# A change to a kernel

A Trainium2 kernel in raw Bass. Each change is traced through the code before it is run; then its result is given, and at the end why.

## The inputs

The reference program's inputs, by name, type and shape:

~~~text
x: float32 [128, 32, 128]
itok_B_0_8: int32 [128]
itok_B_0_2: int32 [128]
L0_cond_W1: float32 [10, 128, 32]
L0_cond_b1: float32 [10, 32]
L0_cond_W2: float32 [10, 32, 128]
L0_cond_b2: float32 [10, 128]
L0_cond_gamma: float32 [10, 128]
L0_cond_beta: float32 [10, 128]
L0_ffn_w_gate: float32 [512, 128]
L0_ffn_w_up: float32 [512, 128]
L0_ffn_w_down: float32 [128, 512]
L1_cond_wi: float32 [5, 128, 512]
L1_cond_wo: float32 [5, 512, 128]
L1_cond_swi: float32 [2, 128, 512]
L1_cond_swo: float32 [2, 512, 128]
L1_cond_g1: float32 [384, 128]
L1_cond_g2: float32 [128, 3]
L1_ffn_ln1_g: float32 [128]
L1_ffn_ln1_b: float32 [128]
L1_ffn_w_qkv: float32 [128, 384]
L1_ffn_b_qkv: float32 [384]
L1_ffn_w_o: float32 [128, 128]
L1_ffn_b_o: float32 [128]
L1_ffn_ln2_g: float32 [128]
L1_ffn_ln2_b: float32 [128]
L1_ffn_gate_w: float32 [128, 8]
L1_ffn_gate_b: float32 [8]
L1_ffn_W1: float32 [8, 128, 512]
L1_ffn_b1: float32 [8, 512]
L1_ffn_W2: float32 [8, 512, 128]
L1_ffn_b2: float32 [8, 128]
~~~

## The kernel

This version passes the check below. Parts that the changes do not touch are left out, as marked.

~~~python
from collections import namedtuple
from contextlib import ExitStack
import numpy as np
import concourse.bass as bass
from concourse import mybir
F32 = mybir.dt.float32
F32R = mybir.dt.float32r
BF16 = mybir.dt.bfloat16
I32 = mybir.dt.int32
ALU = mybir.AluOpType
ACT = mybir.ActivationFunctionType
AX = mybir.AxisListType.X
P = 128
B, S, D = 128, 32, 128
T = B * S
LANG, AD = 10, 32
LA = LANG * AD
INNER = 512
TYPES, NSH = 5, 2
H, DK = 16, 8
E = 8
FF = 512
KF = FF // P
SB = 4
NB = S // SB
W = SB * D
BT = P // S
TT = (B + TYPES * (BT - 1)) // BT
# ... lines 29 to 34 left out
AT = (2 * AB * SB * P - E * (P - 1)) // P
AT -= AT % XR
EB = ET - AT
ROWS = E * T + E * P
RW = D + 2
ZW = 8 * RW
RB = 3
TAG = 2
# ... lines 43 to 45 left out
B_SWI = 2 * TYPES * KF
# ... lines 47 to 50 left out
MAGIC = 1.5 * 2.0 ** 23
OFF = -1.0e30
EPS = 1e-5
HG = H // 4
GW = D // HG
NT = T // P
LO = 32
# ... lines 58 to 60 left out
def adaln_ffn_moe_kernel(nc, a, out):
    ctx = ExitStack()
    def sb(name, shape, dt=F32, stack=None):
        return (stack or ctx).enter_context(nc.sbuf_tensor(name, shape, dt))
    def pb(name, shape, dt=F32, stack=None):
        return (stack or ctx).enter_context(nc.psum_tensor(name, shape, dt))
    def sem(name, stack=None):
        if name in kept:
            return kept[name]
        handle = sems[-1].enter_context(nc.semaphore(name))
        numbers.append(handle.num)
        return handle
    def reuse_semaphores():
        nc.all_engine_barrier(sems_to_clear=range(min(numbers), max(numbers) + 1))
        sems.pop().close()
        sems.append(ctx.enter_context(ExitStack()))
        numbers.clear()
    with ctx:
        kept = {"b_sent": ctx.enter_context(nc.semaphore("b_sent"))}
        sems, numbers = [ctx.enter_context(ExitStack())], []
        x1t = sb("x1t", [P, S, D])
        ident = sb("ident", [P, P])
        tri = sb("tri", [P, P])
        ones = sb("ones", [P, P])
        hmask = sb("hmask", [P, HG])
        low_part = sb("low_part", [P, 1])
        type_slot = sb("type_slot", [P, S], I32)
        type_of_tile = sb("type_of_tile", [1, TT], I32)
# ... lines 89 to 91 left out
        x1_dram = nc.dram_tensor("x1_dram", (T, D), F32, kind="Internal").ap()
        xs_dram = nc.dram_tensor("xs_dram", (TT * P, D), F32, kind="Internal").ap()
        eo_dram = nc.dram_tensor("eo_dram", (TT * P, D), F32, kind="Internal").ap()
        v_dram = nc.dram_tensor("v_dram", (T, D), F32, kind="Internal").ap()
        rows_dram = nc.dram_tensor("rows_dram", (ROWS, RW), F32, kind="Internal").ap()
# ... lines 97 to 122 left out
        base = sb("p_base", [P, E])
# ... lines 124 to 129 left out
        b1, b2, ln2 = sb("b1", [E * KF, P]), sb("b2", [P, E * D]), sb("ln2", [P, 2])
        bT = sb("p_bT", [P, E * KF])
        cws = sb("cws", [P, NSH * KF, 2, D], F32R)
        cwo = sb("cwo", [P, NSH * KF, D])
        with ExitStack() as cond:
            cwt = sb("cwt", [P, B_SWI, D], stack=cond)
# ... lines 136 to 139 left out
            prep = Prepared(*(rowT, spread, tile_of, none, half, vs, x10, wraw, wgm, lng, lnb, bcol, bqk, bkm, bvr, bv, quad, wo,
                      bo, g1, g2, gT, gw, gwm, gbias, gb2, c, wide, base, trash, part, idt, trib, oneb, run, trashi, bT))
            with ExitStack() as layer0:
                x1 = sb("x1", [P, S, D], stack=layer0)
                w1 = sb("w1a", [P, LA], stack=layer0)
                w2 = sb("w2a", [P, 3, D], stack=layer0)
                bias1 = sb("bias1", [P, LA], F32R, layer0)
                tab = sb("tab", [P, 3, D], F32R, layer0)
                lang1h = sb("lang1h", [P, B], F32R, layer0)
                gb = sb("gb", [P, 2, D], stack=layer0)
                wgq = sb("wgq", [P, INNER], BF16, layer0)
                wuq = sb("wuq", [P, INNER], BF16, layer0)
                wdq = sb("wdq", [P, KF, D], BF16, layer0)
                wsc = sb("wsc", [P, 4], stack=layer0)
                KT = [(0, P), (P, P), (2 * P, LA - 2 * P)]
# ... lines 155 to 164 stand in the diff
        biases = (b1, b2, ln2, sb("w2", [P, E * FF]), sb("w1", [P, E * FF]))
        layer_one(nc, a, sb, pb, sem, ident, ones, hmask, type_slot, x1t, eo_dram, v_dram, rows_dram, y_dram,
                  cws, cwo, prep, expert_of_tile, row_of_tile, row_low, row_high, biases)
        combine(nc, sb, sem, x1t, y_dram, out)
# ... lines 169 to 173 left out
def rolled(eng, step, tiles, unroll, drain, tail=1, head=1):
# ... lines 175 to 180 left out
    for t in range(tiles - tail * unroll, tiles + drain):
        step(t // unroll, t, t % unroll)
def behind(n, t, c, lag, unroll):
# ... lines 184 to 341 stand in the diff
    with ExitStack() as st:
        slots_cleared = sem("slots_cleared", st)
        xT = sb("l_xT", [P, 2, W], stack=st)
# ... lines 345 to 366 left out
        magic = sb("l_magic", [P, 1], stack=st)
        am2 = sb("l_am2", [P, 2], stack=st)
        sc2 = sb("l_sc2", [P, 2, 2], stack=st)
        sd_made = sem("l_sd_made", st)
# ... lines 371 to 376 left out
        pg = pb("l_pg", [P, INNER], stack=st)
        pu = pb("l_pu", [P, INNER], stack=st)
        pm = pb("l_pm", [P, INNER], stack=st)
        po = pb("l_po", [P, 2, D], stack=st)
        raw_loaded = sem("l_raw_loaded", st)
        sent = sem("b_sent", st)
        x1_stored, wo_loaded = sem("l_x1_stored", st), sem("l_wo_loaded", st)
        names = ("x_turned xT_made z_made hid_made a_made aT_made a_turned y_made stats mv_made ve_made rs_made "
                 "nm_made ng_made nrm_made amx_made sc_made qs_made xq_made xq_turned xqT_made g_prod u_prod g_made m_made "
                 "am_made sc2_made qs2_made mq_made m_turned mqT_made o_made x1_made parted halfed magic_made hid_padded").split()
        s_ = {n: sem("l_" + n, st) for n in names}
        (x_turned, xT_made, z_made, hid_made, a_made, aT_made, a_turned, y_made, stats, mv_made, ve_made, rs_made,
# ... lines 389 to 394 stand in the diff
            return 0 <= p < NP2
        with nc.Block(no_gpsimd_drain=True) as block:
            @block.tensor
            def _(pe):
                turns_free = [None]
                pa_free = [None]
                def turn_x(b):
                    pe.wait_ge(x_loaded[b], 16)
# ... lines 403 to 405 left out
                    for u in range(SB):
                        last = nc.tensor.transpose(turns[:, u, :], x1[:, b * SB + u, :], ident[:])
                    last.then_inc(x_turned, 1)
                    turns_free[0] = (xT_made, b + 1)
# ... lines 410 to 415 stand in the diff
                    nc.tensor.matmul(z[0:m_, :], bias1[:, o:o + m_], lang1h[:, None, :].to_broadcast([P, SB, B]),
# ... lines 417 to 422 stand in the diff
                                     start=True, stop=False)
                    for k in range(NK):
                        last = nc.tensor.matmul(pa[:], w2[:, k, :], hid[:, b % 2, k, :], start=False,
# ... lines 426 to 443 left out
                    turns_free[0] = (xqT_made, b + 1)
                def up(p, n):
# ... lines 446 to 451 stand in the diff
                    nc.tensor.matmul(pu[:], xqT[:, b % 2, c], wuq[:], start=True, stop=True).then_inc(u_prod, 1)
                def turn_inner(p):
                    for n, dst in enumerate((pm, pa)):
# ... lines 455 to 463 left out
                def down(p):
                    pe.wait_ge(mqT_made, 2 * p + 2)
                    after(pe, x1_made, p)
                    for n in range(2):
                        for k in range(KF):
# ... lines 469 to 474 stand in the diff
                    if block_ok(i):
                        up(2 * i, 0)
# ... lines 477 to 494 left out
                    if block_ok(i):
                        up(2 * i + 1, 1)
# ... lines 497 to 502 stand in the diff
                        down(2 * i)
            @block.scalar
            def _(act):
# ... lines 506 to 514 left out
                def sums(b):
# ... lines 516 to 529 left out
                def quantise(p):
# ... lines 531 to 536 left out
                    act.activation(sd[:, p % 2, :], sc2[:, p % 2, :], ACT.Identity, bias=zero[:, 0:1],
                                   scale=wsc[:, 3:4]).then_inc(sd_made, 1)
                def inner_turned(p):
                    for n, src in enumerate((pm, pa)):
                        act.wait_ge(m_turned, 2 * p + n + 1)
# ... lines 542 to 549 stand in the diff
                        gate(2 * i, 0)
                    if block_ok(i + 2):
                        sums(i + 2)
# ... lines 553 to 569 left out
                        inner_turned(2 * i)
                    if block_ok(i + 3):
# ... lines 572 to 578 stand in the diff
                    dve.wait_ge(a_turned, b + 1)
                    after(dve, nm_made, b - 1)
                    nc.vector.tensor_tensor(y[:, b % 2], turns[:], x1[:, b * SB:(b + 1) * SB, :], ALU.add).then_inc(y_made, 1)
# ... lines 582 to 593 left out
                def rows(b):
                    dve.wait_ge(nrm_made, b + 1)
                    nc.vector.tensor_reduce(amx[:], nrm[:, b % 2], AX, ALU.max, apply_absolute_value=True).then_inc(amx_made, 1)
# ... lines 597 to 599 left out
                    nc.vector.reciprocal(qs[:], sc[:]).then_inc(qs_made, 1)
# ... lines 601 to 616 left out
                def scales(p):
                    dve.wait_ge(m_made, 2 * p + 2)
                    nc.vector.tensor_reduce(am2[:], m[:, p % 2], AX, ALU.max, apply_absolute_value=True).then_inc(am_made, 1)
# ... lines 620 to 623 left out
                    nc.vector.reciprocal(qs2[:, p % 2, :], sc2[:, p % 2, :]).then_inc(qs2_made, 1)
                def outer(p):
                    dve.wait_ge(o_made, p + 1)
                    dve.wait_ge(sd_made, p + 1)
                    for n in range(2):
# ... lines 629 to 636 stand in the diff
                    if block_ok(i + 1):
                        rows(i + 1)
                    if block_ok(i + 2):
                        residual(i + 2)
                    if block_ok(i):
# ... lines 642 to 647 stand in the diff
                    if pair_ok(2 * i - 1):
                        outer(2 * i - 1)
# ... lines 650 to 653 left out
            @block.sync
            def _(sp):
                def store(b):
# ... lines 657 to 663 stand in the diff
                                 (prep.g1[:], a["g1"]), (prep.g2[:], a["g2"]), (prep.quad[:], a["quad"]), (prep.wo[:], a["w_o"]),
                                 (prep.bo[:], a["b_o"].to_broadcast([P, D])), (ln2[:], a["ln2c"]), (prep.gw[:], a["gate_w"]),
                                 (prep.gbias[:], a["gate_b"].to_broadcast([P, E])), (prep.c[:], a["rconsts"]),
                                 (prep.trashi[:], a["tags"].rearrange("(c p) t -> p c t", p=P)),
                                 (prep.bcol[:, 0:1], a["b_qkv"][0:1, 0:D].rearrange("o p -> p o")),
                                 (prep.bcol[:, 1:2], a["b_qkv"][0:1, D:2 * D].rearrange("o p -> p o")),
                                 (prep.bvr[:], a["b_qkv"][0:1, 2 * D:3 * D].to_broadcast([P, D])),
                                 (b1[:], a["m_b1"].rearrange("o (m p) -> (o m) p", p=P)),
                                 (b2[:], a["m_b2"].to_broadcast([P, E * D]))):
# ... lines 673 to 678 stand in the diff
            def _(pool):
                def root(b):
# ... lines 681 to 683 left out
                def scale(b):
                    pool.wait_ge(rs_made, b + 1)
                    after(pool, ng_made, b)
                    for u in range(SB):
                        last = pool.tensor_scalar(nm[:, u, :], y[:, b % 2, u, :], mv[:, u, 0:1], rs[:, u:u + 1],
# ... lines 689 to 694 stand in the diff
                    after(pool, xq_made, b - 1)
                    pool.tensor_tensor(nrm[:, b % 2], ng[:], gb[:, 1:2, :].to_broadcast([P, SB, D]), ALU.add)\
                        .then_inc(nrm_made, 1)
                def part(n):
                    c = slice(n * KF, (n + 1) * KF)
                    pool.wait_ge(raw_loaded, 16)
                    pool.tensor_copy(cws[:, c, 0], raw[:, c]).then_inc(parted, 1)
                    pool.wait_ge(parted, 2 * n + 1)
                    pool.tensor_tensor(cws[:, c, 1], raw[:, c], cws[:, c, 0].bitcast(F32), ALU.subtract).then_inc(parted, 1)
# ... lines 704 to 716 stand in the diff
                        scale(i + 2)
                    if pair_ok(2 * i - 2):
# ... lines 719 to 723 left out
                pool.wait_ge(sent, 16 * S)
def typed_experts(nc, sb, pb, sem, ident, ones, tri, hmask, low_part, type_slot, type_of_tile, x1_dram, x1t, xs_dram, eo_dram,
# ... lines 726 to 728 left out
    C_W, C_O, C_T = 0, E, 2 * E
    with ExitStack() as st:
# ... lines 731 to 739 left out
        offs = sb("e_offs", [P, P], stack=st)
# ... lines 741 to 751 left out
        py = [pb(f"e_py{q}", [P, 512], stack=st) for q in range(2)]
        loaded = [sem(f"e_loaded{q}", st) for q in range(U)]
        w_held = sem("e_w_held", st)
        stored = [sem(f"e_stored{q}", st) for q in range(R)]
        x_turned, xT_made, a_summed, c_summed, a_made, c_made, y_summed, y_made = (
            sem("e_" + n, st) for n in ("x_turned", "xT_made", "a_summed", "c_summed", "a_made", "c_made", "y_summed", "y_made"))
        names = ("part_made spread_made gslot_made g_turned g_high g_low rows_summed lnb_made offs_made wg_made b_summed bnat_made "
                 "b_turned b_made trash_made wide_made g_z gh_made g_summed halfed ones_made xt_loaded").split()
        s_ = {n: sem("e_" + n, st) for n in names}
        (part_made, spread_made, gslot_made, g_turned, g_high, g_low, rows_summed, lnb_made, offs_made, wg_made, b_summed, bnat_made,
         b_turned, b_made, trash_made, wide_made, g_z, gh_made, g_summed, halfed, ones_made, xt_loaded) = (s_[n] for n in names)
        with nc.Block(no_gpsimd_drain=True) as block:
            @block.sync
            def _(sp):
                for q in range(U):
                    sp.dma_start(xs[:, q], xs_dram[q * P:(q + 1) * P, :]).then_inc(loaded[q], 16)
                def step(n, t, c):
                    if within(t + U, TT):
                        sp.wait_ge(x_turned, t + 1)
                        sp.dma_start(xs[:, c], xs_dram[bass.ds((t + U) * P, P), :]).then_inc(loaded[c], 16)
                    if within(t - 2, TT):
                        sp.wait_ge(y_made, t - 1)
                        sp.dma_start(eo_dram[bass.ds((t - 2) * P, P), :], y[:, (c - 2) % R]).then_inc(stored[(c - 2) % R], 16)
                for i in range(NB):
                    sp.dma_start(x1t[:, i * SB:(i + 1) * SB, :], x1_dram[i * W:(i + 1) * W, :].rearrange("(u p) d -> p u d", p=P))\
                        .then_inc(xt_loaded, 16)
                rolled(sp, step, TT, U, 2)
                sp.wait_ge(xt_loaded, 16 * NB)
                for q in range(R):
                    sp.wait_ge(stored[q], 16 * (TT // R))
            @block.gpsimd
            def _(pool):
                pool.memset(none[:], 0.0)
                pool.memset(half[:], -0.5).then_inc(halfed, 1)
                pool.wait_ge(halfed, 1)
                pool.memset(vs[:], 0.0).then_inc(ones_made, 1)
                pool.wait_ge(ones_made, 1)
                pool.tensor_copy(vs[:, :, :, HG, :].rearrange("p u b (g c) -> p (u b) g c", g=HG)[:, :, :, 0:HG],
                                 quad[:, None, None, :].to_broadcast([P, SB * BT, HG, HG]))
            @block.tensor
            def _(pe):
                held = {}
                def gate_first():
                    pe.wait_ge(a_made, TT)
                    pe.wait_ge(c_made, TT)
# ... lines 797 to 810 left out
                def sums_of_biases():
                    pe.wait_ge(xT_made, TT)
# ... lines 813 to 815 left out
                    pe.wait_ge(y_made, TT)
# ... lines 817 to 822 left out
                    nc.tensor.matmul(py[0][:, 2 * D:2 * D + E], offs[:], gw[:], start=True, stop=True).then_inc(b_summed, 1)
# ... lines 824 to 830 left out
                def turn(n, t, c):
# ... lines 832 to 834 left out
                    nc.tensor.transpose(pT[q][:, 0:P], xs[:, c], ident[:]).then_inc(x_turned, 1)
# ... lines 836 to 877 left out
            def _(act):
                def turned(n, t, c):
                    q = c % 2
                    act.wait_ge(x_turned, t + 1)
                    after(act, c_summed, t - 1)
                    act.activation(xT[:, q], pT[q][:, 0:P], ACT.Copy).then_inc(xT_made, 1)
                def hold(n, t, c):
                    e = act.value_load(type_of_tile[0:1, bass.ds(t, 1)], min_val=0, max_val=TYPES - 1)
                    after(act, c_summed, t - V + 1)
                    to = held_w[:, c % V].rearrange("p (k f) -> p k f", k=KF)
                    act.activation(to, w1[:, bass.ds(e * KF, KF), :], ACT.Copy).then_inc(w_held, 1)
                def hidden(n, t, c):
                    q = c % 2
                    act.wait_ge(a_summed, t + 1)
                    after(act, y_summed, t - 1)
                    act.activation(h[:, q, 0:HF], pa[q][:, 0:HF], ACT.Relu).then_inc(a_made, 1)
                act.wait_ge(g_turned, 1)
                act.activation(xh[:], py[0][:, 0:B], ACT.Copy).then_inc(g_high, 1)
                for t in range(2):
                    hold(0, t, t)
                    turned(0, t, t)
                def step(n, t, c):
                    if within(t + 2, TT):
                        hold(*behind(n, t, c, -2, U))
                    if within(t, TT):
                        hidden(n, t, c)
                    if within(t + 2, TT):
                        turned(*behind(n, t, c, -2, U))
                rolled(act, step, TT, U, 0)
                for n, z in enumerate((pa[0], pc[0])):
                    act.wait_ge(g_z, n + 1)
                    act.activation(h[:, n], z[:], ACT.Relu).then_inc(gh_made, 1)
                act.wait_ge(g_summed, 2)
                act.activation(gT[:, 1:3].rearrange("p j b -> p (j b)"), py[1][:, 0:2 * B], ACT.Copy)
# ... lines 912 to 979 left out
def layer_one(nc, a, sb, pb, sem, ident, ones, hmask, type_slot, x1t, eo_dram, v_dram, rows_dram, y_dram,
# ... lines 981 to 987 left out
    with ExitStack() as st:
        b1, b2, gbc, ew2, ew1 = biases
# ... lines 990 to 1035 left out
        slotw = sb("u_slotw", [P, 2, SB], stack=st)
        dl, ex, ex1 = (sb("u_" + n, [P, SB], stack=st) for n in ("dl", "ex", "ex1"))
        count, lens, endt, rend = (sb("u_" + n, [P, E], stack=st) for n in ("count", "lens", "endt", "rend"))
# ... lines 1039 to 1041 left out
        cnti = sb("u_cnti", [P, E], I32, st)
        cnts = sb("u_cnts", [P, E], I32, st)
        past, gaps, rises = (sb("u_" + n, [P, E - 1, EB], stack=st) for n in ("past", "gaps", "rises"))
        totile, gsum, rowf, rsum, over, room = (sb("u_" + n, [P, EB], stack=st) for n in
                                                ("totile", "gsum", "rowf", "rsum", "over", "room"))
# ... lines 1047 to 1062 left out
        py = pb("u_py", [P, W], stack=st)
# ... lines 1064 to 1071 left out
        s_ = {n: sem("u_" + n, st) for n in names}
# ... lines 1073 to 1090 left out
        C_W, C_O, C_T = 0, E, 2 * E
        FIRST, LAST = -4, NB + 6
# ... lines 1093 to 1112 left out
        with nc.Block(no_gpsimd_drain=True) as block:
# ... lines 1114 to 2066 left out
                def link(ins, signal, done):
                    done[0] += 1
                    ins.then_inc(signal, 1)
                    dve.wait_ge(signal, done[0])
# ... lines 2071 to 2324 left out
        with nc.Block(no_gpsimd_drain=True) as block:
            @block.sync
            def _(sp):
                for i in range(NB):
                    sp.dma_start(y[:, i, 0], y_view[:, 0, i * SB:(i + 1) * SB, :]).then_inc(loaded[i], 16)
                for i in range(0, NB, 2):
                    sp.wait_ge(o_made, i + 1)
                    sp.dma_start(out_view[:, i * SB:(i + 1) * SB, :], o[:, i]).then_inc(stored, 16)
                sp.wait_ge(stored, 16 * NB)
            @block.scalar
            def _(act):
                for i in range(NB):
                    act.dma_start(y[:, i, 1], y_view[:, 1, i * SB:(i + 1) * SB, :]).then_inc(loaded[i], 16)
                for i in range(1, NB, 2):
                    act.wait_ge(o_made, i + 1)
                    act.dma_start(out_view[:, i * SB:(i + 1) * SB, :], o[:, i]).then_inc(stored, 16)
            @block.vector
            def _(dve):
                for i in range(NB):
                    dve.wait_ge(loaded[i], 32)
                    after(dve, o_made, i - 1)
                    nc.vector.tensor_tensor(t[:, i % 2], y[:, i, 0], y[:, i, 1], ALU.add).then_inc(t_made, 1)
                    dve.wait_ge(t_made, i + 1)
                    nc.vector.tensor_tensor(o[:, i], t[:, i % 2], x1[:, i * SB:(i + 1) * SB, :], ALU.add).then_inc(o_made, 1)
# ... lines 2349 to 2355 left out
    return np.ascontiguousarray(np.concatenate(parts, axis=1))
# ... lines 2357 to 2361 left out
    ids = np.zeros((P, S, 2, TAG), np.int32)
    ids[..., 0] = (np.arange(P)[:, None] * S + np.arange(S)[None, :])[:, :, None]
    ids[..., 1] = ids[..., 0] + T * np.arange(2)
# ... lines 2365 to 2423 left out
~~~

## The check

Each version is built for the chip and then run in the instruction-level simulator with its race detector on. The run must end, and the outputs must be finite and agree with the reference within bounds. A version can fail by a data race, a semaphore race, a deadlock, NaN or inf, wrong values, a read of memory that it has not written, or a refusal by the build. The simulator fills memory that was never written with NaN and refuses most reads of bytes that still belong to an earlier tile.

## Change 1, to the kernel above

~~~diff
--- before.py
+++ after.py
@@ -155,10 +155,10 @@
                 zero = sb("zero", [P, ZW], stack=layer0)
                 x_loaded = [sem(f"x_loaded{q}") for q in range(NB)]
                 w_loaded, rows_cleared = sem("w_loaded"), sem("rows_cleared")
-                setup(nc, a, sb, pb, sem, x1, ident, tri, ones, hmask, low_part, type_slot, type_of_tile, xs_dram,
-                      w1, w2, bias1, tab, lang1h, gb, wgq, wuq, wdq, wsc, KT, zero, x_loaded, w_loaded, rows_cleared)
+                begin = setup(nc, a, sb, sem, layer0, x1, ident, tri, ones, hmask, low_part, type_slot, type_of_tile, xs_dram,
+                              w1, w2, bias1, tab, lang1h, gb, wgq, wuq, wdq, wsc, KT, zero, x_loaded, w_loaded, rows_cleared)
                 layer_zero(nc, a, sb, pb, sem, x1, ident, w1, w2, bias1, tab, lang1h, gb, KT, wgq, wuq, wdq, wsc,
-                           type_slot, xs_dram, x1_dram, rows_dram, zero, cwt, cws, cwo, b1, b2, ln2, prep, x_loaded, w_loaded, rows_cleared)
+                           type_slot, xs_dram, x1_dram, rows_dram, zero, cwt, cws, cwo, b1, b2, ln2, prep, x_loaded, w_loaded, rows_cleared, begin)
             typed_experts(nc, sb, pb, sem, ident, ones, tri, hmask, low_part, type_slot, type_of_tile, x1_dram, x1t, xs_dram, eo_dram,
                           cwt[:, 0:B_WO], cwt[:, B_WO:B_SWI], cws, cwo, b1, ln2, prep)
         reuse_semaphores()
@@ -184,158 +184,158 @@
     return n + (c - lag) // unroll, t - lag, (c - lag) % unroll
 def within(t, tiles):
     return not isinstance(t, int) or 0 <= t < tiles
-def setup(nc, a, sb, pb, sem, x1, ident, tri, ones, hmask, low_part, type_slot, type_of_tile, xs_dram,
+Begin = namedtuple("Begin", """sync scalar gpsimd dve_tables dve_weights dve_slots pe_gains pe_means pe_ranks
+                   identified tabled weighted gained slotted cleared""")
+def setup(nc, a, sb, sem, st, x1, ident, tri, ones, hmask, low_part, type_slot, type_of_tile, xs_dram,
           w1, w2, bias1, tab, lang1h, gb, wgq, wuq, wdq, wsc, KT, zero, x_loaded, w_loaded, rows_cleared):
-    with ExitStack() as st:
-        braw = sb("s_braw", [P, LA], stack=st)
-        traw = sb("s_traw", [P, 3, D], stack=st)
-        bhi = sb("s_bhi", [2 * LO, LA], F32R, st)
-        thi = sb("s_thi", [2 * LO, 3, D], F32R, st)
-        ids = sb("s_ids", [2 * LO, B], I32, st)
-        idf = sb("s_idf", [2 * LO, B], stack=st)
-        ty = sb("s_ty", [P, 1], I32, st)
-        tyf = sb("s_tyf", [P, 1], stack=st)
-        consts = sb("s_consts", [P, 3 * P + HG + 1 + TYPES + S + TT], stack=st)
-        ffw = sb("s_ffw", [P, 3, INNER], stack=st)
-        tot = sb("s_tot", [P, 3], stack=st)
-        msc = sb("s_msc", [P, 3], stack=st)
-        inv = sb("s_inv", [P, 3], stack=st)
-        rnd = sb("s_rnd", [P, 3, INNER], stack=st)
-        t1h = sb("s_t1h", [P, TYPES], stack=st)
-        cnt = sb("s_cnt", [P, TYPES], stack=st)
-        cnti = sb("s_cnti", [P, TYPES], I32, st)
-        cnts = sb("s_cnts", [P, TYPES], I32, st)
-        padf = sb("s_padf", [P, TYPES], stack=st)
-        endt = sb("s_endt", [P, TYPES], stack=st)
-        offs = sb("s_offs", [P, TYPES], stack=st)
-        slot = sb("s_slot", [P, TYPES], stack=st)
-        slotw = sb("s_slotw", [P, TYPES], stack=st)
-        slot1 = sb("s_slot1", [P, 1], stack=st)
-        row1 = sb("s_row1", [P, 1], stack=st)
-        tslot = sb("s_tslot", [P, S], stack=st)
-        past = sb("s_past", [1, TYPES - 1, TT], stack=st)
-        totile = sb("s_totile", [1, TT], stack=st)
-        ps = pb("s_ps", [P, 512], stack=st)
-        ps2 = pb("s_ps2", [P, 512], stack=st)
-        ps3 = pb("s_ps3", [P, 512], stack=st)
-        ps4 = pb("s_ps4", [P, 512], stack=st)
-        ld_ty = sem("ld_ty", st)
-        ld_t, ld_f, ld_c = (sem(n, st) for n in ("ld_t", "ld_f", "ld_c"))
-        cleared, diag, sums, means, tabs, ranks, ty1h, step, gbd = (
-            sem("s_" + n, st) for n in
-            ("cleared", "diag", "sums", "means", "tabs", "ranks", "ty1h", "step", "gbd"))
-        C_I, C_T, C_1, C_H, C_M, C_P, C_S, C_J = np.cumsum([0, P, P, P, HG, 1, TYPES, S]).tolist()
-        with nc.Block(no_gpsimd_drain=True) as block:
-            @block.sync
-            def _(sp):
-                sp.dma_start(consts[:], a["consts"]).then_inc(ld_c, 16)
-                sp.dma_start(x1[:, 0:SB, :], a["x"][:, 0:SB, :]).then_inc(x_loaded[0], 16)
-                sp.dma_start(w1[:], a["W1"]).then_inc(w_loaded, 16)
-                for k, (o, n) in enumerate(KT):
-                    sp.dma_start(w2[0:n, k, :], a["W2"][o:o + n, :]).then_inc(w_loaded, 16)
-                for n, name in enumerate(("w_gate", "w_up", "w_down")):
-                    sp.dma_start(ffw[:, n, :], a[name]).then_inc(ld_f, 16)
-                sp.wait_ge(cleared, 1)
-                sp.dma_start(xs_dram.rearrange("(p j) d -> p j d", p=P), zero[:, None, 0:D].to_broadcast([P, TT, D]))\
-                    .then_inc(rows_cleared, 16)
-            @block.scalar
-            def _(act):
-                act.dma_start(ty[:], a["types"]).then_inc(ld_ty, 16)
-                act.dma_start(ids[:], a["langs"].to_broadcast([2 * LO, B])).then_inc(ld_t, 16)
-                act.wait_ge(cleared, 2)
-                for r in (0, LO):
-                    act.dma_start(braw[r:r + LANG, :], a["b1"].to_broadcast([LANG, LA])).then_inc(ld_t, 16)
-                    act.dma_start(traw[r:r + LANG, :, :], a["tab"]).then_inc(ld_t, 16)
-                for q in range(1, NB):
-                    act.dma_start(x1[:, q * SB:(q + 1) * SB, :], a["x"][:, q * SB:(q + 1) * SB, :])\
-                       .then_inc(x_loaded[q], 16)
-            @block.gpsimd
-            def _(pool):
-                pool.memset(zero[:], 0.0).then_inc(cleared, 1)
-                pool.memset(braw[:], 0.0)
-                pool.memset(traw[:], 0.0).then_inc(cleared, 1)
-                pool.wait_ge(ld_t, 16 * 5)
-                for n, r in enumerate((0, LO)):
-                    v = braw[r:r + LO, :].rearrange("p (l c) -> p l c", l=LANG)
-                    pool.affine_select(out=v, in_=v, compare_op=ALU.is_equal, fill=OFF if n == 0 else 0.0, base=0,
-                                       pattern=[[-1, LANG], [0, AD]], channel_multiplier=1).then_inc(diag, 1)
-                    pool.wait_ge(diag, n + 1)
-            @block.vector
-            def _(dve):
-                done = [0]
-                def link(ins):
-                    done[0] += 1
-                    ins.then_inc(step, 1)
-                    dve.wait_ge(step, done[0])
-                nc.vector.memset(w2[KT[-1][1]:P, len(KT) - 1, :], 0.0)
-                dve.wait_ge(ld_c, 16)
-                nc.vector.tensor_copy(ident[:], consts[:, C_I:C_T])
-                nc.vector.tensor_copy(tri[:], consts[:, C_T:C_1])
-                nc.vector.tensor_copy(hmask[:], consts[:, C_H:C_M])
-                nc.vector.tensor_copy(low_part[:], consts[:, C_M:C_P])
-                link(nc.vector.tensor_copy(ones[:], consts[:, C_1:C_H]))
-                dve.wait_ge(ld_ty, 16)
-                link(nc.vector.tensor_copy(tyf[:], ty[:]))
-                nc.vector.tensor_scalar(t1h[:], consts[:, C_P:C_S], tyf[:, 0:1], None, ALU.is_equal).then_inc(ty1h, 1)
-                dve.wait_ge(ranks, 1)
-                link(nc.vector.tensor_scalar(cnt[:], ps2[:, 0:TYPES], float(BT - 1), None, ALU.add))
-                link(nc.vector.tensor_copy(cnti[:], cnt[:]))
-                link(nc.vector.tensor_scalar(cnts[:], cnti[:], 2, 2, ALU.logical_shift_right, ALU.logical_shift_left))
-                link(nc.vector.tensor_copy(padf[:], cnts[:]))
-                link(nc.vector.tensor_copy(endt[:, 0:1], padf[:, 0:1]))
-                for n in range(1, TYPES):
-                    link(nc.vector.tensor_tensor(endt[:, n:n + 1], endt[:, n - 1:n], padf[:, n:n + 1], ALU.add))
-                link(nc.vector.tensor_tensor(offs[:], endt[:], padf[:], ALU.subtract))
-                link(nc.vector.tensor_tensor(slot[:], offs[:], ps3[:, 0:TYPES], ALU.add))
-                link(nc.vector.tensor_tensor(slotw[:], slot[:], t1h[:], ALU.mult))
-                link(nc.vector.tensor_reduce(slot1[:], slotw[:], AX, ALU.add))
-                link(nc.vector.tensor_scalar(row1[:], slot1[:], float(S), None, ALU.mult))
-                link(nc.vector.tensor_scalar(tslot[:], consts[:, C_S:C_J], row1[:, 0:1], None, ALU.add))
-                nc.vector.tensor_copy(type_slot[:], tslot[:])
-                lines = [1, TYPES - 1, TT]
-                link(nc.vector.tensor_tensor(past[:], consts[0:1, None, C_J:C_J + TT].to_broadcast(lines),
-                                             endt[0:1, 0:TYPES - 1, None].to_broadcast(lines), ALU.is_ge))
-                link(nc.vector.tensor_reduce(totile[0:1, :], past[0:1, :, :].rearrange("p n j -> p j n"), AX, ALU.add))
-                link(nc.vector.tensor_copy(type_of_tile[0:1, :], totile[0:1, :]))
-                dve.wait_ge(ld_t, 16 * 5)
-                link(nc.vector.tensor_copy(idf[:], ids[:]))
-                nc.vector.tensor_scalar(lang1h[0:2 * LO, :], idf[:], consts[0:2 * LO, C_M:C_P], None, ALU.is_equal)
-                nc.vector.tensor_copy(thi[:], traw[0:2 * LO])
-                nc.vector.tensor_copy(tab[2 * LO:P], traw[2 * LO:P])
-                nc.vector.tensor_copy(bias1[2 * LO:P, :], braw[2 * LO:P, :])
-                nc.vector.tensor_copy(lang1h[2 * LO:P, :], braw[2 * LO:P, 0:B])
-                dve.wait_ge(diag, 2)
-                link(nc.vector.tensor_copy(bhi[:], braw[0:2 * LO, :]))
-                nc.vector.tensor_copy(tab[0:LO], thi[0:LO].bitcast(F32))
-                nc.vector.tensor_copy(bias1[0:LO, :], bhi[0:LO, :].bitcast(F32))
-                nc.vector.tensor_tensor(tab[LO:2 * LO], traw[LO:2 * LO], thi[LO:2 * LO].bitcast(F32), ALU.subtract)
-                nc.vector.tensor_tensor(bias1[LO:2 * LO, :], braw[LO:2 * LO, :], bhi[LO:2 * LO, :].bitcast(F32),
-                                        ALU.subtract).then_inc(tabs, 1)
-                dve.wait_ge(ld_f, 16 * 3)
-                nc.vector.tensor_reduce(tot[:], ffw[:], AX, ALU.add, apply_absolute_value=True).then_inc(sums, 1)
-                dve.wait_ge(means, 1)
-                link(nc.vector.tensor_scalar(msc[:], ps[:, 0:3], 1.0 / (D * INNER), 1e-5, ALU.mult, ALU.max))
-                link(nc.vector.tensor_scalar(wsc[:, 0:3], msc[:], 1.0 / 127.0, None, ALU.mult))
-                link(nc.vector.tensor_scalar(wsc[:, 3:4], wsc[:, 2:3], 127.0, None, ALU.mult))
-                link(nc.vector.reciprocal(inv[:], msc[:]))
-                for n in range(3):
-                    link(nc.vector.tensor_scalar(rnd[:, n, :], ffw[:, n, :], inv[:, n:n + 1], MAGIC, ALU.mult, ALU.add))
-                link(nc.vector.tensor_scalar(rnd[:], rnd[:], MAGIC - 1.0, MAGIC + 1.0, ALU.max, ALU.min))
-                for n, q in enumerate((wgq[:], wuq[:], wdq[:].rearrange("p k d -> p (k d)"))):
-                    link(nc.vector.tensor_scalar(q, rnd[:, n, :], MAGIC, None, ALU.subtract))
-                dve.wait_ge(gbd, 1)
-                link(nc.vector.tensor_copy(gb[:], ps4[:, 0:2 * D].rearrange("p (n d) -> p n d", n=2)))
-            @block.tensor
-            def _(pe):
-                pe.wait_ge(ty1h, 1)
-                nc.tensor.matmul(ps2[:, 0:TYPES], ones[:], t1h[:], start=True, stop=True)
-                nc.tensor.matmul(ps3[:, 0:TYPES], tri[:], t1h[:], start=True, stop=True).then_inc(ranks, 1)
-                pe.wait_ge(tabs, 1)
-                nc.tensor.matmul(ps4[:, 0:2 * D], lang1h[:], tab[:, 0:2, :], start=True, stop=True).then_inc(gbd, 1)
-                pe.wait_ge(sums, 1)
-                nc.tensor.matmul(ps[:, 0:3], ones[:], tot[:], start=True, stop=True).then_inc(means, 1)
+    braw = sb("s_braw", [P, LA], stack=st)
+    traw = sb("s_traw", [P, 3, D], stack=st)
+    bhi = sb("s_bhi", [2 * LO, LA], F32R, st)
+    thi = sb("s_thi", [2 * LO, 3, D], F32R, st)
+    ids = sb("s_ids", [2 * LO, B], I32, st)
+    idf = sb("s_idf", [2 * LO, B], stack=st)
+    ty = sb("s_ty", [P, 1], I32, st)
+    tyf = sb("s_tyf", [P, 1], stack=st)
+    consts = sb("s_consts", [P, 3 * P + HG + 1 + TYPES + S + TT], stack=st)
+    ffw = sb("s_ffw", [P, 3, INNER], stack=st)
+    tot = sb("s_tot", [P, 3], stack=st)
+    msc = sb("s_msc", [P, 3], stack=st)
+    inv = sb("s_inv", [P, 3], stack=st)
+    rnd = sb("s_rnd", [P, 3, INNER], stack=st)
+    t1h = sb("s_t1h", [P, TYPES], stack=st)
+    cnt = sb("s_cnt", [P, TYPES], stack=st)
+    cnti = sb("s_cnti", [P, TYPES], I32, st)
+    cnts = sb("s_cnts", [P, TYPES], I32, st)
+    padf = sb("s_padf", [P, TYPES], stack=st)
+    endt = sb("s_endt", [P, TYPES], stack=st)
+    offs = sb("s_offs", [P, TYPES], stack=st)
+    slot = sb("s_slot", [P, TYPES], stack=st)
+    slotw = sb("s_slotw", [P, TYPES], stack=st)
+    slot1 = sb("s_slot1", [P, 1], stack=st)
+    row1 = sb("s_row1", [P, 1], stack=st)
+    tslot = sb("s_tslot", [P, S], stack=st)
+    past = sb("s_past", [1, TYPES - 1, TT], stack=st)
+    totile = sb("s_totile", [1, TT], stack=st)
+    warm = sb("s_warm", [P, 1], stack=st)
+    ld_ty, ld_t, ld_f, ld_c = (sem(n, st) for n in ("ld_ty", "ld_t", "ld_f", "ld_c"))
+    cleared, diag, sums, means, tabled, identified, weighted, gained, slotted, ranks, ty1h, step, gbd = (
+        sem("s_" + n, st) for n in
+        ("cleared", "diag", "sums", "means", "tabs", "identified", "weighted", "gained", "slotted", "ranks", "ty1h", "step", "gbd"))
+    C_I, C_T, C_1, C_H, C_M, C_P, C_S, C_J = np.cumsum([0, P, P, P, HG, 1, TYPES, S]).tolist()
+    done = [0]
+    def link(dve, ins):
+        done[0] += 1
+        ins.then_inc(step, 1)
+        dve.wait_ge(step, done[0])
+    def sync(sp):
+        sp.dma_start(consts[:], a["consts"]).then_inc(ld_c, 16)
+        sp.dma_start(x1[:, 0:SB, :], a["x"][:, 0:SB, :]).then_inc(x_loaded[0], 16)
+        sp.dma_start(w1[:], a["W1"]).then_inc(w_loaded, 16)
+        for k, (o, n) in enumerate(KT):
+            sp.dma_start(w2[0:n, k, :], a["W2"][o:o + n, :]).then_inc(w_loaded, 16)
+        for n, name in enumerate(("w_gate", "w_up", "w_down")):
+            sp.dma_start(ffw[:, n, :], a[name]).then_inc(ld_f, 16)
+        for q in range(2, NB):
+            sp.dma_start(x1[:, q * SB:(q + 1) * SB, :], a["x"][:, q * SB:(q + 1) * SB, :]).then_inc(x_loaded[q], 16)
+    def scalar(act):
+        act.dma_start(ids[:], a["langs"].to_broadcast([2 * LO, B])).then_inc(ld_t, 16)
+        act.dma_start(ty[:], a["types"]).then_inc(ld_ty, 16)
+        act.wait_ge(cleared, 1)
+        for r in (0, LO):
+            act.dma_start(braw[r:r + LANG, :], a["b1"].to_broadcast([LANG, LA])).then_inc(ld_t, 16)
+        act.wait_ge(cleared, 2)
+        for r in (0, LO):
+            act.dma_start(traw[r:r + LANG, :, :], a["tab"]).then_inc(ld_t, 16)
+        act.dma_start(x1[:, SB:2 * SB, :], a["x"][:, SB:2 * SB, :]).then_inc(x_loaded[1], 16)
+        act.wait_ge(cleared, 3)
+        act.activation(warm[:], zero[:, 0:1], ACT.Silu)
+    def gpsimd(pool):
+        pool.memset(braw[:], 0.0).then_inc(cleared, 1)
+        pool.memset(traw[:], 0.0).then_inc(cleared, 1)
+        pool.memset(zero[:], 0.0).then_inc(cleared, 1)
+        pool.wait_ge(ld_t, 16 * 5)
+        for n, r in enumerate((0, LO)):
+            v = braw[r:r + LO, :].rearrange("p (l c) -> p l c", l=LANG)
+            pool.affine_select(out=v, in_=v, compare_op=ALU.is_equal, fill=OFF if n == 0 else 0.0, base=0,
+                               pattern=[[-1, LANG], [0, AD]], channel_multiplier=1).then_inc(diag, 1)
+            pool.wait_ge(diag, n + 1)
+    def dve_tables(dve):
+        nc.vector.memset(w2[KT[-1][1]:P, len(KT) - 1, :], 0.0)
+        dve.wait_ge(ld_c, 16)
+        nc.vector.tensor_copy(ident[:], consts[:, C_I:C_T]).then_inc(identified, 1)
+        nc.vector.tensor_copy(low_part[:], consts[:, C_M:C_P])
+        link(dve, nc.vector.tensor_copy(ones[:], consts[:, C_1:C_H]))
+        dve.wait_ge(ld_t, 16 * 5)
+        link(dve, nc.vector.tensor_copy(idf[:], ids[:]))
+        nc.vector.tensor_scalar(lang1h[0:2 * LO, :], idf[:], consts[0:2 * LO, C_M:C_P], None, ALU.is_equal)
+        nc.vector.tensor_copy(lang1h[2 * LO:P, :], braw[2 * LO:P, 0:B])
+        nc.vector.tensor_copy(bias1[2 * LO:P, :], braw[2 * LO:P, :])
+        dve.wait_ge(diag, 2)
+        link(dve, nc.vector.tensor_copy(bhi[:], braw[0:2 * LO, :]))
+        nc.vector.tensor_copy(bias1[0:LO, :], bhi[0:LO, :].bitcast(F32))
+        nc.vector.tensor_tensor(bias1[LO:2 * LO, :], braw[LO:2 * LO, :], bhi[LO:2 * LO, :].bitcast(F32),
+                                ALU.subtract).then_inc(tabled, 1)
+        link(dve, nc.vector.tensor_copy(thi[:], traw[0:2 * LO]))
+        nc.vector.tensor_copy(tab[2 * LO:P], traw[2 * LO:P])
+        nc.vector.tensor_copy(tab[0:LO], thi[0:LO].bitcast(F32))
+        nc.vector.tensor_tensor(tab[LO:2 * LO], traw[LO:2 * LO], thi[LO:2 * LO].bitcast(F32), ALU.subtract).then_inc(tabled, 1)
+    def dve_weights(dve, sums_of_rows, gains):
+        dve.wait_ge(ld_ty, 16)
+        link(dve, nc.vector.tensor_copy(tyf[:], ty[:]))
+        nc.vector.tensor_copy(tri[:], consts[:, C_T:C_1])
+        nc.vector.tensor_scalar(t1h[:], consts[:, C_P:C_S], tyf[:, 0:1], None, ALU.is_equal).then_inc(ty1h, 1)
+        dve.wait_ge(ld_f, 16 * 3)
+        nc.vector.tensor_reduce(tot[:], ffw[:], AX, ALU.add, apply_absolute_value=True).then_inc(sums, 1)
+        nc.vector.tensor_copy(hmask[:], consts[:, C_H:C_M])
+        dve.wait_ge(gbd, 1)
+        nc.vector.tensor_copy(gb[:], gains.rearrange("p (n d) -> p n d", n=2)).then_inc(gained, 1)
+        dve.wait_ge(means, 1)
+        link(dve, nc.vector.tensor_scalar(msc[:], sums_of_rows, 1.0 / (D * INNER), 1e-5, ALU.mult, ALU.max))
+        nc.vector.tensor_scalar(wsc[:, 0:3], msc[:], 1.0 / 127.0, None, ALU.mult).then_inc(step, 1)
+        done[0] += 1
+        link(dve, nc.vector.reciprocal(inv[:], msc[:]))
+        nc.vector.tensor_scalar(wsc[:, 3:4], wsc[:, 2:3], 127.0, None, ALU.mult)
+        for n in range(3):
+            last = nc.vector.tensor_scalar(rnd[:, n, :], ffw[:, n, :], inv[:, n:n + 1], MAGIC, ALU.mult, ALU.add)
+        link(dve, last)
+        link(dve, nc.vector.tensor_scalar(rnd[:], rnd[:], MAGIC - 1.0, MAGIC + 1.0, ALU.max, ALU.min))
+        for n, q in enumerate((wgq[:], wuq[:], wdq[:].rearrange("p k d -> p (k d)"))):
+            last = nc.vector.tensor_scalar(q, rnd[:, n, :], MAGIC, None, ALU.subtract)
+        last.then_inc(weighted, 1)
+        dve.wait_ge(weighted, 1)
+    def dve_slots(dve, totals, ranked):
+        dve.wait_ge(ranks, 1)
+        link(dve, nc.vector.tensor_scalar(cnt[:], totals, float(BT - 1), None, ALU.add))
+        link(dve, nc.vector.tensor_copy(cnti[:], cnt[:]))
+        link(dve, nc.vector.tensor_scalar(cnts[:], cnti[:], 2, 2, ALU.logical_shift_right, ALU.logical_shift_left))
+        link(dve, nc.vector.tensor_copy(padf[:], cnts[:]))
+        link(dve, nc.vector.tensor_tensor_scan(endt[:], ones[:, 0:TYPES], padf[:], 0.0, ALU.mult, ALU.add))
+        link(dve, nc.vector.tensor_tensor(offs[:], endt[:], padf[:], ALU.subtract))
+        link(dve, nc.vector.tensor_tensor(slot[:], offs[:], ranked, ALU.add))
+        link(dve, nc.vector.tensor_tensor(slotw[:], slot[:], t1h[:], ALU.mult))
+        link(dve, nc.vector.tensor_reduce(slot1[:], slotw[:], AX, ALU.add))
+        link(dve, nc.vector.tensor_scalar(row1[:], slot1[:], float(S), None, ALU.mult))
+        link(dve, nc.vector.tensor_scalar(tslot[:], consts[:, C_S:C_J], row1[:, 0:1], None, ALU.add))
+        nc.vector.tensor_copy(type_slot[:], tslot[:]).then_inc(slotted, 1)
+        lines = [1, TYPES - 1, TT]
+        link(dve, nc.vector.tensor_tensor(past[:], consts[0:1, None, C_J:C_J + TT].to_broadcast(lines),
+                                          endt[0:1, 0:TYPES - 1, None].to_broadcast(lines), ALU.is_ge))
+        link(dve, nc.vector.tensor_reduce(totile[0:1, :], past[0:1, :, :].rearrange("p n j -> p j n"), AX, ALU.add))
+        link(dve, nc.vector.tensor_copy(type_of_tile[0:1, :], totile[0:1, :]))
+    def pe_gains(pe, gains):
+        pe.wait_ge(tabled, 2)
+        nc.tensor.matmul(gains, lang1h[:], tab[:, 0:2, :], start=True, stop=True).then_inc(gbd, 1)
+    def pe_means(pe, sums_of_rows):
+        pe.wait_ge(sums, 1)
+        nc.tensor.matmul(sums_of_rows, ones[:], tot[:], start=True, stop=True).then_inc(means, 1)
+    def pe_ranks(pe, totals, ranked):
+        pe.wait_ge(ty1h, 1)
+        nc.tensor.matmul(totals, ones[:], t1h[:], start=True, stop=True)
+        nc.tensor.matmul(ranked, tri[:], t1h[:], start=True, stop=True).then_inc(ranks, 1)
+    return Begin(sync, scalar, gpsimd, dve_tables, dve_weights, dve_slots, pe_gains, pe_means, pe_ranks,
+                 identified, tabled, weighted, gained, slotted, cleared)
 def layer_zero(nc, a, sb, pb, sem, x1, ident, w1, w2, bias1, tab, lang1h, gb, KT, wgq, wuq, wdq, wsc,
-               type_slot, xs_dram, x1_dram, rows_dram, zero, cwt, cws, cwo, b1, b2, ln2, prep, x_loaded, w_loaded, rows_cleared):
+               type_slot, xs_dram, x1_dram, rows_dram, zero, cwt, cws, cwo, b1, b2, ln2, prep, x_loaded, w_loaded, rows_cleared, begin):
     NK = len(KT)
     NP2 = S // 2
     FIRST, LAST = -4, NB
@@ -389,6 +389,8 @@
          nm_made, ng_made, nrm_made, amx_made, sc_made, qs_made, xq_made, xq_turned, xqT_made, g_prod, u_prod, g_made, m_made,
          am_made, sc2_made, qs2_made, mq_made, m_turned, mqT_made, o_made, x1_made, parted, halfed,
          magic_made, hid_padded) = (s_[n] for n in names)
+        gains, sums_of_rows = pm[:, 0:2 * D], po[:, 0, 0:3]
+        totals_of_types, ranks_of_types = pg[:, 0:TYPES], pu[:, 0:TYPES]
         def block_ok(b):
             return 0 <= b < NB
         def pair_ok(p):
@@ -410,6 +412,8 @@
                 def first(b, k):
                     o, m_ = KT[k]
                     pe.wait_ge(xT_made, b + 1)
+                    if b == 0:
+                        pe.wait_ge(begin.tabled, 1)
                     after(pe, hid_made, NK * b + k - 1)
                     z = pz[(NK * b + k) % 2]
                     nc.tensor.matmul(z[0:m_, :], w1[:, o:o + m_], xT[:, b % 2], start=True, stop=False)
@@ -417,6 +421,8 @@
                                      start=False, stop=True).then_inc(z_made, 1)
                 def second(b):
                     pe.wait_ge(hid_made, NK * b + NK)
+                    if b == 0:
+                        pe.wait_ge(begin.tabled, 2)
                     if pa_free[0]:
                         pe.wait_ge(*pa_free[0])
                     nc.tensor.matmul(pa[:], tab[:, 2, :], lang1h[:, None, :].to_broadcast([P, SB, B]),
@@ -446,6 +452,9 @@
                     s = 2 * p + n
                     b, c = s // SB, slice((s % SB) * D, (s % SB + 1) * D)
                     pe.wait_ge(xqT_made, b + 1)
+                    if s == 0:
+                        pe.wait_ge(begin.weighted, 1)
+                        pe.wait_ge(begin.slotted, 1)
                     after(pe, g_made, s)
                     nc.tensor.matmul(pg[:], xqT[:, b % 2, c], wgq[:], start=True, stop=True).then_inc(g_prod, 1)
                     after(pe, m_made, s)
@@ -469,6 +478,7 @@
                             last = nc.tensor.matmul(po[:, n, :], mqT[:, n, k * P:(k + 1) * P], wdq[:, k, :],
                                                     start=(k == 0), stop=(k == KF - 1))
                     last.then_inc(o_made, 1)
+                pe.wait_ge(begin.identified, 1)
                 pe.wait_ge(w_loaded, 16 * 4)
                 pe.wait_ge(hid_padded, 1)
                 for i in range(FIRST, LAST + 1):
@@ -497,6 +507,10 @@
                         turn_inner(2 * i)
                     if block_ok(i + 3):
                         first(i + 3, 2)
+                    if i == FIRST + 1:
+                        begin.pe_gains(pe, gains)
+                        begin.pe_means(pe, sums_of_rows)
+                        begin.pe_ranks(pe, totals_of_types, ranks_of_types)
                     if block_ok(i + 4):
                         turn_x(i + 4)
                     if block_ok(i):
@@ -542,8 +556,7 @@
                         if n == 0:
                             after(act, o_made, p)
                         act.activation(mqT[:, n, :], src[:], ACT.Copy, bias=-MAGIC).then_inc(mqT_made, 1)
-                act.dma_start(rows_dram.rearrange("(p a r) d -> p a (r d)", p=P, r=ZW // RW),
-                              zero[:, None, :].to_broadcast([P, ROWS * RW // (P * ZW), ZW])).then_inc(slots_cleared, 16)
+                begin.scalar(act)
                 act.wait_ge(magic_made, 1)
                 for i in range(FIRST, LAST + 1):
                     if block_ok(i):
@@ -572,7 +585,6 @@
                         hidden(i + 3, 2)
                     if block_ok(i + 4):
                         turned(i + 4)
-                act.wait_ge(slots_cleared, 16)
             @block.vector
             def _(dve):
                 def residual(b):
@@ -629,8 +641,10 @@
                         v = x1[:, 2 * p + n, :]
                         last = nc.vector.scalar_tensor_tensor(v, po[:, n, :], sd[:, p % 2, n:n + 1], v, ALU.mult, ALU.add)
                     last.then_inc(x1_made, 1)
+                nc.vector.memset(magic[:], MAGIC).then_inc(magic_made, 1)
                 nc.vector.memset(hid[KT[-1][1]:P, :, NK - 1, :], 0.0).then_inc(hid_padded, 1)
-                nc.vector.memset(magic[:], MAGIC).then_inc(magic_made, 1)
+                begin.dve_tables(dve)
+                begin.dve_weights(dve, sums_of_rows, gains)
                 for i in range(FIRST, LAST + 1):
                     if block_ok(i):
                         inner(2 * i, 0)
@@ -642,6 +656,8 @@
                         inner(2 * i, 1)
                     if block_ok(i + 2):
                         statistics(i + 2)
+                    if i == FIRST + 2:
+                        begin.dve_slots(dve, totals_of_types, ranks_of_types)
                     if block_ok(i):
                         scales(2 * i)
                         inner(2 * i + 1, 0)
@@ -657,7 +673,11 @@
                     sp.wait_ge(x1_made, 2 * b + 2)
                     sp.dma_start(x1_dram.rearrange("(b s) d -> b s d", b=B)[:, b * SB:(b + 1) * SB, :],
                                  x1[:, b * SB:(b + 1) * SB, :]).then_inc(x1_stored, 16)
+                begin.sync(sp)
                 sp.dma_start(raw[:], a["cw"][:, B_SWI:B_SWO, :]).then_inc(raw_loaded, 16)
+                sp.wait_ge(begin.cleared, 3)
+                sp.dma_start(xs_dram.rearrange("(p j) d -> p j d", p=P), zero[:, None, 0:D].to_broadcast([P, TT, D]))\
+                    .then_inc(rows_cleared, 16)
                 sp.dma_start(cwo[:], a["cw"][:, B_SWO:CB, :]).then_inc(wo_loaded, 16)
                 sp.dma_start(cwt[:], a["cw"][:, 0:B_SWI, :]).then_inc(wo_loaded, 16)
                 for dst, src in ((prep.wraw[:], a["w_qkv"]), (prep.lng[:], a["ln1_g"]), (prep.lnb[:], a["ln1_b"]),
@@ -673,6 +693,10 @@
                     sp.dma_start(dst, src).then_inc(wo_loaded, 16)
                 for b in range(NB):
                     store(b)
+                    if b == 0:
+                        sp.dma_start(rows_dram.rearrange("(p a r) d -> p a (r d)", p=P, r=ZW // RW),
+                                     zero[:, None, :].to_broadcast([P, ROWS * RW // (P * ZW), ZW])).then_inc(slots_cleared, 16)
+                sp.wait_ge(slots_cleared, 16)
                 sp.wait_ge(wo_loaded, 16 * 20)
                 sp.wait_ge(x1_stored, 16 * NB)
             @block.gpsimd
@@ -689,6 +713,8 @@
                                                   ALU.subtract, ALU.mult)
                     last.then_inc(nm_made, 1)
                     pool.wait_ge(nm_made, b + 1)
+                    if b == 0:
+                        pool.wait_ge(begin.gained, 1)
                     pool.tensor_tensor(ng[:], nm[:], gb[:, 0:1, :].to_broadcast([P, SB, D]), ALU.mult)\
                         .then_inc(ng_made, 1)
                     pool.wait_ge(ng_made, b + 1)
@@ -704,13 +730,16 @@
                 def scatter(p):
                     pool.wait_ge(x1_made, p + 1)
                     if p == 0:
+                        pool.wait_ge(begin.slotted, 1)
+                        pool.wait_ge(rows_cleared, 16)
+                    if p == 0:
                         pool.tensor_copy(prep.x10[:], x1[:, 0, :])
                     for s in (2 * p, 2 * p + 1):
                         pool.indirect_dma_start(xs_dram, bass.IndirectOffsetOnAxis(ap=type_slot[:, s:s + 1], axis=0),
                                                 x1[:, s, :], None).then_inc(sent, 16)
+                begin.gpsimd(pool)
                 pool.memset(half[:], -0.5).then_inc(halfed, 1)
                 pool.wait_ge(halfed, 1)
-                pool.wait_ge(rows_cleared, 16)
                 for i in range(FIRST, LAST + 1):
                     if block_ok(i + 2):
                         root(i + 2)
~~~

### Trace

1. Hunks in order.
 - Call site: `setup` gets `layer0` in place of `pb` and returns `begin`; `layer_zero` receives it.
 - `setup`: the `s_` buffers move onto `layer0`; ps, ps2, ps3 and ps4 go; the block becomes nine functions. New semaphores are identified, weighted, gained and slotted. `tabs` is incremented twice. A scan replaces the endt loop, and a Silu `warm` is added.
 - `layer_zero` names: gains = pm, sums_of_rows = po, totals = pg, ranks = pu.
 - PE: waits in `first`, `second`, `up` and before the loop; three matmul groups at i == FIRST + 1.
 - ACT: the rows_dram clear goes and `begin.scalar` comes.
 - DVE: magic and hid memsets are swapped; tables and weights precede the loop; slots run at i == FIRST + 2.
 - SP: `begin.sync`, the xs clear, and the rows_dram clear after store(0).
 - Pool: `begin.gpsimd` first, a gained wait in `scale`, slotted and rows_cleared waits in `scatter`.

2. Python plumbing. `Begin` has 15 fields: nine functions and six semaphores. The return lists nine and then `identified, tabled, weighted, gained, slotted, cleared`, in field order. The semaphore tuple has 13 targets and 13 strings. `done = [0]` is shared by all DVE pieces, which are called in stream order: tables, weights, slots. That closes.

3. Space. Moved buffers grow the live set by ffw 6144, rnd 6144, traw 1536, thi 1536, braw 1280, bhi 1280, consts 1848 (462 words, TT = 36), past 576 and smaller ones: about 21 KiB. The other live buffers lie partly in lines left out, so no total can be formed. PSUM loses four banks of setup and adds none. Four semaphores are added; about 70 are visible here.

4. Startup cycle? Pool: three memsets raise cleared to 3, with no wait before them. ACT: ids and ty, then `wait_ge(cleared, 1)`, braw twice, `wait_ge(cleared, 2)`, traw twice. ld_t reaches 16 + 32 + 32 = 80, which is `16 * 5`. Pool then passes `ld_t` and raises diag to 2. DVE passes ld_c, ld_t 80 and diag 2, and raises tabled to 2. ACT waits `magic_made`, which is DVE's first instruction. No cycle so far.

5. Can DVE hang in `dve_weights`, before its loop? It waits `gbd` and `means`, both produced by PE at i = -3. Before them PE needs identified (DVE tables), w_loaded 64 (w1 and three w2 pieces on SP) and hid_padded (DVE's second instruction). At i = -4 it runs turn_x(0). At i = -3 it runs first(0, k), needing xT_made 1 from ACT, tabled 1, and for k = 2 an earlier hid_made from ACT's `hidden`. The visible DVE loop has no work at i = -4 or -3. Then pe_gains needs tabled 2, pe_means needs sums (incremented before DVE waits gbd), and pe_ranks needs ty1h (before sums). DVE proceeds. The PE lines between are partly left out, but block 0's `residual` is at DVE i = -2, so nothing printed makes PE need the DVE loop at -3.

6. Does `up(0, 0)` hang on slotted? DVE at i = -2 runs residual(0), statistics(0), then `dve_slots`, which waits ranks 1, already reached in PE trip -3. `up` begins at i = 0. Pool's `scale(0)` waits gained, incremented before DVE's loop. SP waits only cleared 3 before the long list, and store(0) waits x1_made 2. Pool's scatter(0) waits slotted and rows_cleared; SP issues that clear before any store. No cycle.

7. Is a borrowed bank overwritten before it is read? pg and pu: up(0, 0) waits slotted; the inc is on the type_slot copy, after the linked reads of totals and ranked. pm: gb is copied before DVE's loop, while turn_inner(0) follows up(0), which waited weighted, and weighted is later in DVE order than the gb copy. po: msc is read and linked before weighted. The four groups use separate tensors. pg, pu and pm are `[P, INNER]` fp32, 2 KiB, one bank each. Each group is one `start=True` matmul, and later users start afresh, so stale has_written bits do no harm.

8. First readers of what setup made, now without the block's barrier.
 - ident: `wait_ge(begin.identified, 1)` before the PE loop.
 - bias1 and lang1h: every part is written before the first tabled inc.
 - tab and the zero rows of w2: `second(0)` waits tabled 2. The matmul into `pa` from tab and then w2 comes after.
 - tri: copied ahead of t1h in DVE's stream; ty1h is on t1h. The skill's PSUM page calls VectorE's queue strict FIFO, and an engine's increment fires on its instruction's completion. Completion of the earlier copy follows from the engine's one in-order pipeline.
 - wgq, wuq, wdq, wsc: `up` at s == 0 waits weighted. ACT's quantise reaches wsc through later signals.
 - gb: Pool waits gained. type_slot: Pool waits slotted.
 - zero: ACT waits cleared 3 itself before `warm`, which also covers `bias=zero[:, 0:1]`; SP waits cleared 3.
 - x1 blocks: q = 0 and 2 to 7 on SP, 1 on ACT; each has its own semaphore and PE waits it.

9. Same-engine reads on DVE. The Trainium skill's VectorE page warns that the DRAIN alone does not make a read-after-write safe. tyf, idf, bhi and thi are linked. wsc[:, 0:3] increments step without a wait, then the linked reciprocal waits a count that includes both, so wsc[:, 2:3] is complete before `wsc[:, 3:4]` reads it. rnd: three writes, with `link` on the last; its count cannot be reached before the others in this in-order engine finish. The clamp is linked. `wsc[:, 3:4]` is followed by links and weighted. ones is linked before the scan reads it. All closed.

10. Wrong values from the scan? `tensor_tensor_scan(endt, ones, padf, 0.0, mult, add)` gives state = 1 * state + padf, the running sum that the five old adds made. Operands are fp32 SBUF `[P, 5]`. The rest of the arithmetic is unchanged.

11. Pool and DMA conflicts. affine_select writes braw rows 0 to 63 after ld_t 80, while DVE reads rows 64 to 127 meanwhile: disjoint. DVE reads braw 0 to 63 only after diag 2. The ffw loads share ld_f, but only the full 48 is waited; likewise ld_t 80. The xs clear and scatter share xs_dram, ordered by `pool.wait_ge(rows_cleared, 16)` at p == 0. The rows_dram clear has no printed reader in this block, and SP waits slots_cleared 16 after the store loop; the removed ACT wait is thus replaced. cleared is raised by Pool alone, in order.

12. Is `warm` legal? ACT Silu from SBUF to SBUF `[P, 1]`, reading a cleared column; nobody reads the result. Silu is a listed function. The gate's own lines are left out, so its use there is not shown.

13. Weighing. No fault was met. The riskiest new access is the borrowing of pg and pu by the rank matmuls, closed by `pe.wait_ge(begin.slotted, 1)` ahead of the first `up`. What remains open is the SBUF total and the omitted PE lines. The forecast is that the version passes.

Verdict before the run: it passes the check (chance of passing: 82 in 100).

### Result

The version passed the check. It also gave the right result on a Trainium2 chip.

## Why change 1 passed

A near version failed with a data race:

~~~text
RaceCondition: Single-core race (core 0)
READ(zero) without proper synchronization with prior op WRITE(zero) which is Pool instruction #7, but this READ is only synchronized with Pool instructions through #4. The current op is SDMA packets on HWDGE queue of SP (qSPDynamicHW) engines 0,1,2,3,4,5,6,7,8,9,10,11,12,13,14,15 (#16 on engine 0).
Prior Instruction I-1965 :  PL Memset out=[dt.float32@zero_set:[[1040, 128], [1, 1040]]] mode=Const constant=0  update:S[s_cleared]++1
[cut]
~~~

From that version to this one:

~~~diff
--- before.py
+++ after.py
@@ -186,5 +186,5 @@
     return not isinstance(t, int) or 0 <= t < tiles
 Begin = namedtuple("Begin", """sync scalar gpsimd dve_tables dve_weights dve_slots pe_gains pe_means pe_ranks
-                   identified tabled weighted gained slotted""")
+                   identified tabled weighted gained slotted cleared""")
 def setup(nc, a, sb, sem, st, x1, ident, tri, ones, hmask, low_part, type_slot, type_of_tile, xs_dram,
           w1, w2, bias1, tab, lang1h, gb, wgq, wuq, wdq, wsc, KT, zero, x_loaded, w_loaded, rows_cleared):
@@ -334,5 +334,5 @@
         nc.tensor.matmul(ranked, tri[:], t1h[:], start=True, stop=True).then_inc(ranks, 1)
     return Begin(sync, scalar, gpsimd, dve_tables, dve_weights, dve_slots, pe_gains, pe_means, pe_ranks,
-                 identified, tabled, weighted, gained, slotted)
+                 identified, tabled, weighted, gained, slotted, cleared)
 def layer_zero(nc, a, sb, pb, sem, x1, ident, w1, w2, bias1, tab, lang1h, gb, KT, wgq, wuq, wdq, wsc,
                type_slot, xs_dram, x1_dram, rows_dram, zero, cwt, cws, cwo, b1, b2, ln2, prep, x_loaded, w_loaded, rows_cleared, begin):
@@ -676,4 +676,5 @@
                 begin.sync(sp)
                 sp.dma_start(raw[:], a["cw"][:, B_SWI:B_SWO, :]).then_inc(raw_loaded, 16)
+                sp.wait_ge(begin.cleared, 3)
                 sp.dma_start(xs_dram.rearrange("(p j) d -> p j d", p=P), zero[:, None, 0:D].to_broadcast([P, TT, D]))\
                     .then_inc(rows_cleared, 16)
~~~

The riskiest point is `zero`. The kernel before the change clears it first and SP waits `sp.wait_ge(cleared, 1)`; the ACT clear of `rows_dram` came after the whole setup block had ended. The change makes the `zero` memset the third on Pool, moves the `rows_dram` clear from ACT to SP, where the `xs_dram` clear already was, and drops that block boundary.

`sp.wait_ge(begin.cleared, 3)` now stands before the `xs_dram` DMA. Pool alone raises `cleared`, once per memset, so 3 means all three have finished. The `rows_dram` DMA follows later in the same SP stream, so the wait covers it too.

The near version lacks this wait, and `Begin` does not carry `cleared`. Its message names a READ of `zero` by DMA packets on SP's queue against Pool's Memset with `update:S[s_cleared]++1`, #7, while the read is synchronized only through #4. The reading line is not named; likely it is the `xs_dram` clear, SP's first read of `zero`.

The deciding rule comes from the code and the message: with no barrier or block end between them, a DMA is ordered after another engine's write only by a wait. The skill's DMA page adds that such waits happen on the issuing sequencer. The borrowed banks hold by `begin.slotted`, `begin.weighted` and DVE's order. The near version on a chip is not run.

The trace in hindsight. Step 8 decided it: "SP waits cleared 3" closes the read of `zero`, though step 13 ranked the borrowed banks as riskier.

Step 10 is false in "the five old adds made": the old code had one copy into `endt[:, 0:1]` and four adds, n = 1 to 4. The sum is the same.

Step 3 is false in "about 70 are visible here": 70 counts setup and `layer_zero` only. `typed_experts` takes 31 more named ones before `reuse_semaphores()`, besides the `loaded` and `stored` lists: over 100.

The SBUF total and the PE lines of step 5 rested on left-out code. The build and run settle the fit and the absence of a hang for this version; the chip run gave the right result.

To carry over. When a block's end is removed and its memsets are reordered, recount for each DMA that reads a cleared buffer which semaphore value means that very memset, and check that the issuing engine waits for it, directly or through a later signal that covers it.
